# A change to a kernel

A Trainium2 kernel in raw Bass. Each change is traced through the code before it is run; then its result is given, and at the end why.

## The inputs

From the reference program:

~~~python
kernel_name = 'mk_seq_preln_d1_jaxref_r4_7795d9'
~~~

The reference program's inputs, by name, type and shape:

~~~text
L0_attn_x: float32 [16, 512, 256]
L0_attn_mask: int32 [2, 512]
L0_attn_Wq: float32 [256, 256]
L0_attn_Wk: float32 [256, 256]
L0_attn_Wv: float32 [256, 256]
L0_attn_gq: float32 [16]
L0_attn_bq: float32 [16]
L0_attn_gk: float32 [16]
L0_attn_bk: float32 [16]
L0_attn_Wo: float32 [256, 256]
L0_attn_bo: float32 [256]
L0_ffn_w_ln1: float32 [256]
L0_ffn_Wq: float32 [256, 1024]
L0_ffn_Wkva: float32 [256, 64]
L0_ffn_Wkvb: float32 [32, 512]
L0_ffn_Wo: float32 [1024, 256]
L0_ffn_w_ln2: float32 [256]
L0_ffn_Wgate: float32 [256, 8]
L0_ffn_expert_bias: float32 [8]
L0_ffn_Wg: float32 [8, 256, 128]
L0_ffn_Wu: float32 [8, 256, 128]
L0_ffn_Wd: float32 [8, 128, 256]
L0_ffn_sWg: float32 [1, 256, 128]
L0_ffn_sWu: float32 [1, 256, 128]
L0_ffn_sWd: float32 [1, 128, 256]
~~~

## The kernel

This version passes the check below. Parts that the changes do not touch are left out, as marked.

~~~python
from contextlib import ExitStack
import numpy as np
import concourse.bass as bass
from concourse import mybir
F32 = mybir.dt.float32
F32R = mybir.dt.float32r
BF16 = mybir.dt.bfloat16
ALU = mybir.AluOpType
ACT = mybir.ActivationFunctionType
AX = mybir.AxisListType
P = 128
NB, L, C = 16, 512, 256
NT = L // P
KC = C // P
H = 16
D = C // H
HP = 32
G = 4
NG = H // G
M = 1
NM = G // M
SPLITS = 6
SLOTS = 8
SD = SPLITS * D
R = 32
DK = 2 * R
E, I = 8, 128
# ... lines 28 to 33 stand in the diff
    return ACT_COPIES[n % len(ACT_COPIES)]
def act_count(n):
    return sum(acts(i) for i in range(n))
ACT_BLOCKS = act_count(BLOCKS)
DVE_BLOCKS = BLOCKS - ACT_BLOCKS
ORDER = (0, 1, 2, 3)
def tile_of(u):
# ... lines 41 to 46 stand in the diff
    def at(self, b, n):
        return b * self.per_batch + (self.before + n)
# ... lines 49 to 52 left out
def _build(nc, ctx, dram):
    base = (nc.sbuf_base + 63) // 64 * 64
    place = [base]
    def at(name, shape, dt, offset):
        return nc.alloc_sbuf_tensor_at(name, shape, dt, offset=offset)
# ... lines 58 to 62 left out
    def new(name, shape, dt):
        x = at(name, shape, dt, place[0])
        place[0] += size(shape, dt)
        return x
# ... lines 67 to 73 left out
    wgate = new("wgate", [P, 2, KC, E], F32R)
# ... lines 75 to 80 stand in the diff
    gam = new("gam", [P, 2, D], F32)
# ... lines 82 to 90 left out
    squares = new("squares", [P, NT], F32)
# ... lines 92 to 98 stand in the diff
    lmax = new("lmax", [P, NT], F32)
# ... lines 100 to 116 left out
    place[0] += 4096
    o1h = at("o1h", [P, KC, L], F32R, region_x)
    o1l = at("o1l", [P, KC, L], F32R, region_x + 4096)
# ... lines 120 to 126 stand in the diff
    hidh = at("hidh", [P, 2, L], F32R, region_q + 8192)
    hidl = at("hidl", [P, 2, L], F32R, region_q + 12288)
    lgt = at("lgt", [P, L], F32, region_q + 16384)
    region_p = place[0]
# ... lines 131 to 136 stand in the diff
    stk = at("stk", [P, 2, 2 * H, SLOTS, D], BF16, o + 12288)
    sqs = at("sqs", [P, NT, C], F32, o)
    kf = at("kf", [P, L], F32, o)
# ... lines 140 to 145 left out
    va = new("va", [P, NT, H, HP], F32)
    khh = new("khh", [P, L], F32R)
    kll = new("kll", [P, L], F32R)
# ... lines 149 to 157 stand in the diff
    r_woa = new("r_woa", [P, KC, C], F32)
# ... lines 159 to 171 left out
    scores = ctx.enter_context(nc.psum_tensor("scores", [P, 4, 512], F32))
    bank = [scores[:, i] for i in range(4)]
    bank += [ctx.enter_context(nc.psum_tensor(f"bank{i}", [P, 512], F32))[:, :] for i in range(4, 8)]
    def sem(name):
        return ctx.enter_context(nc.semaphore(name))
# ... lines 177 to 197 left out
    root_ready = Signal(sem("root_ready"), NT)
# ... lines 199 to 205 stand in the diff
    stackt_act = Signal(sem("stackt_act"), 2 * NT)
    stackt_dve = Signal(sem("stackt_dve"), 2 * NT)
# ... lines 208 to 219 left out
    ql_ready = Signal(sem("ql_ready"), 2 * NT)
# ... lines 221 to 237 stand in the diff
    outt_psum = Signal(sem("outt_psum"), NG)
    rs1_ready = Signal(sem("rs1_ready"), NG)
    otok_ready = Signal(sem("otok_ready"), NG)
    o1_psum = Signal(sem("o1_psum"), KC)
    o1h_ready = Signal(sem("o1h_ready"), KC)
    o1l_ready = Signal(sem("o1l_ready"), KC)
# ... lines 244 to 266 left out
    class Chain:
# ... lines 268 to 274 left out
        def link(self, ins):
            self.n += 1
            ins.then_inc(self.sem, 1)
# ... lines 278 to 287 stand in the diff
    TOKEN_BANK = (2, 4, 4)
# ... lines 289 to 296 left out
    def _(sp):
        def load(dst, src):
            sp.dma_start(dst, src).then_inc(raw_loaded, 16)
            n_raw[0] += 16
# ... lines 301 to 316 left out
        load(r_d[:, 0], dram["swd"][0])
        load(r_d[:, 1:NE], dram["wd"].rearrange("e i c -> i e c"))
        load(r_gate[:, :, :], dram["wgate"].rearrange("(k p) e -> p k e", p=P))
# ... lines 320 to 325 stand in the diff
        load(coskt[R:2 * R], dram["cos_t"])
        load(coskt[2 * R:3 * R], dram["sin_t"])
        for n, (g_, b_) in enumerate((("gq", "bq"), ("gk", "bk"))):
            load(gam[:, n], dram[g_].rearrange("(o d) -> o d", o=1).to_broadcast([P, D]))
            load(bet[:, n], dram[b_].rearrange("(o d) -> o d", o=1).to_broadcast([P, D]))
        load(bo[:, :], dram["bo"].rearrange("(o d) -> o d", o=1).to_broadcast([P, C]))
        load(ebias[:, :], dram["ebias"].rearrange("(o d) -> o d", o=1).to_broadcast([P, E]))
        load(r_woa[:, :, :], dram["wo1t"].rearrange("(k p) n -> p k n", p=P))
# ... lines 334 to 344 stand in the diff
    @block.gpsimd
    def _(pool):
# ... lines 347 to 349 left out
        nc.gpsimd.memset(va[:, :, :, :], 0.0).then_inc(va_zeroed, 1)
        pool.wait_ge(va_zeroed, 1)
        nc.gpsimd.memset(va[:, :, :, D], 1.0).then_inc(va_zeroed, 1)
# ... lines 353 to 356 left out
        def spread_sums(b):
            for g in range(NG):
# ... lines 359 to 362 left out
                nc.gpsimd.tensor_copy(rexp[:, :, :, :], rsum[:, g * NT:(g + 1) * NT].unsqueeze(3).to_broadcast([P, NT, G, HP])).then_inc(rexp_ready.sem, 1)
# ... lines 364 to 366 left out
                nc.gpsimd.tensor_tensor(otl[:, g], onm[:, :], oth[:, g].bitcast(F32), ALU.subtract).then_inc(otl_ready.sem, 1)
        root(0, 0, 0, 1)
        def sequence(b, last):
            chain.start(b)
            pool.wait_ge(xn_ready.sem, xn_ready.at(b, NT))
# ... lines 372 to 378 stand in the diff
                y, y2, w = rq[:, s, 0], rq[:, s, 1], rq[:, s, 2]
# ... lines 380 to 391 left out
                nc.gpsimd.tensor_tensor(v, v, bet[:, :, :].unsqueeze(2).to_broadcast([P, 2, H, D]), ALU.add).then_inc(qhat_ready.sem, 1)
# ... lines 393 to 424 left out
    def _(pe):
        mm = nc.tensor.matmul
# ... lines 427 to 456 left out
        def project_v(b, t):
            if t == 0:
                pe.wait_ge(down_added.sem, down_added.at(b, 0))
            for m, (x_, w_) in enumerate(TERMS):
                for k in range(KC):
                    ins = mm(bank[4 + t][:, 0:C], XT[x_][:, k, t * P:(t + 1) * P], wqkv[:, w_, k, 2 * C:3 * C],
                             start=m == 0 and k == 0, stop=m == 2 and k == KC - 1)
            ins.then_inc(v_psum.sem, 1)
# ... lines 465 to 471 stand in the diff
                    copied = stackt_dve if quad % 2 else stackt_act
                    pe.wait_ge(copied.sem, copied.at(b, (n - 4) // 2 + 1))
                else:
                    pe.wait_ge(v_ready.sem, v_ready.at(b, quad + 1))
                out = bank[4 + quad].bitcast(BF16)
                for i in range(8):
# ... lines 478 to 531 stand in the diff
        def project_first(b, k):
            for t in range(NT):
                if t == 0:
                    pe.wait_ge(o1h_ready.sem, o1h_ready.at(b, k + 1))
                    pe.wait_ge(o1l_ready.sem, o1l_ready.at(b, k + 1))
                for m, (x_, w_) in enumerate(TERMS):
                    ins = mm(bank[t][:, 0:C], (o1h, o1l)[x_][:, k, t * P:(t + 1) * P], woa[:, w_, k],
                             start=m == 0 and k == 0, stop=m == 2 and k == KC - 1)
                if k == KC - 1:
                    ins.then_inc(y_psum.sem, 1)
        def transpose_sums(b, g):
            pe.wait_ge(rexp_ready.sem, rexp_ready.at(b, g + 1))
            if g > 0:
                pe.wait_ge(onm_ready.sem, onm_ready.at(b, g))
# ... lines 546 to 580 stand in the diff
                    if t == 0:
                        pe.wait_ge(oth_ready.sem, oth_ready.at(b, g + 1))
                        pe.wait_ge(otl_ready.sem, otl_ready.at(b, g + 1))
                    for m, (x_, w_) in enumerate(TERMS):
                        ins = mm(bank[t][:, 0:C], (oth, otl)[x_][:, g, t * P:(t + 1) * P], wob[:, w_, g],
                                 start=m == 0 and g == 0, stop=m == 2 and g == NG - 1)
                if g == NG - 1:
                    ins.then_inc(y_psum.sem, 1)
# ... lines 589 to 641 left out
        def sequence(b, last):
# ... lines 643 to 648 left out
            for t in range(NT):
# ... lines 650 to 656 stand in the diff
# ... lines 657 to 670 left out
# ... lines 671 to 677 stand in the diff
# ... lines 678 to 699 left out
    def _(act):
        chain = Chain(act, act_link, ACT_LINKS)
        def copy(out, in_, **k):
            return nc.scalar.activation(out, in_, ACT.Copy, **k)
        act.wait_ge(raw_loaded, n_raw[0])
        for raw, w, gains in SPLIT:
            if gains:
                act.wait_ge(scaled, gains)
            copy(w[:, 0], raw[tuple([slice(None)] * len(raw.shape))]).then_inc(hi_ready, 1)
        act.preload_act_table_set("natural_log_exp_and_others")
        def split_tokens(b, stage):
            for k in range(KC):
                act.wait_ge(xt_psum.sem, xt_psum.at(b, stage * KC + k + 1))
                copy(xth[:, k], bank[TOKEN_BANK[stage] + k][:, :]).then_inc(xth_ready.sem, 1)
        def copy_stack(b, t):
# ... lines 715 to 742 stand in the diff
            act.wait_ge(o1_psum.sem, o1_psum.at(b, k + 1))
            copy(o1h[:, k], bank[7][:, :]).then_inc(o1h_ready.sem, 1)
# ... lines 745 to 774 stand in the diff
                t = step - 1
                if 0 <= t < NT:
# ... lines 777 to 781 left out
                    nc.scalar.activation(rq[:, s, 0], lnv[:, s], ACT.Exp, scale=-0.5).then_inc(root_ready.sem, 1)
# ... lines 783 to 790 left out
                if 0 <= t < NT:
                    act.wait_ge(v_psum.sem, v_psum.at(b, t + 1))
                    copy(va[:, t, :, 0:D], bank[4 + t][:, 0:C].rearrange("p (h d) -> p h d", h=H)).then_inc(v_ready.sem, 1)
                t = step - 2
                if 0 <= t < NT:
# ... lines 796 to 801 left out
                    copy(stk[:, s, 0:H, 0:3], qv.to_broadcast([P, H, 3, D]))
                    copy(stk[:, s, H:2 * H, 0:4:3], kv.to_broadcast([P, H, 2, D]))
# ... lines 804 to 810 stand in the diff
# ... lines 811 to 814 left out
                if n < 2 * NT:
# ... lines 816 to 819 left out
                    copy(qf[:, s, :, 0:R], bank[n % 4].rearrange("p (h d) -> p h d", h=8)[:, :, 0:R]).then_inc(nope_ready.sem, 1)
                if 1 <= n <= 2 * NT:
# ... lines 822 to 825 left out
                    copy(stq[:, (n - 1) % 2, :, 0], qf[:, (n - 1) % 2]).then_inc(qh_ready.sem, 1)
                if n == KV_STEP:
                    act.wait_ge(kv_psum.sem, kv_psum.at(b, 1))
                    copy(kf[0:3 * R], bank[6][0:3 * R]).then_inc(kv_copied.sem, 1)
                if n == KV_STEP + 5:
                    act.wait_ge(kf_ready.sem, kf_ready.at(b, 1))
                    copy(khh[0:DK], kf[0:DK])
                    copy(khh[DK:2 * DK], kf[0:DK]).then_inc(khh_ready.sem, 1)
# ... lines 834 to 840 stand in the diff
            split_tokens(b, 2)
            act.wait_ge(gatet_psum.sem, gatet_psum.at(b, 1))
            copy(lgt[0:E], bank[3][0:E, :]).then_inc(gatet_copied.sem, 1)
            act.wait_ge(logits_ready.sem, logits_ready.at(b, 1))
            nc.scalar.activation(pexp[:, :, :], lsh[:, :, :], ACT.Exp).then_inc(pexp_ready.sem, 1)
            for e in range(NE):
# ... lines 847 to 852 left out
                copy(hidh[:, s], hid[:, s]).then_inc(hidh_ready.sem, 1)
# ... lines 854 to 862 left out
    def _(dve):
        chain = Chain(dve, dve_link, DVE_LINKS)
        tt, ts, stt = nc.vector.tensor_tensor, nc.vector.tensor_scalar, nc.vector.scalar_tensor_tensor
# ... lines 866 to 868 left out
        nc.vector.reduce_sum(r_sum[:, :, :], r_qkv[:, :, 0:2 * C].rearrange("p k (h d) -> p k h d", d=D), axis=AX.X).then_inc(centred, 1)
# ... lines 870 to 897 left out
        for n, (raw, w, _) in enumerate(SPLIT):
            dve.wait_ge(hi_ready, n + 1)
            raw_ = raw[tuple([slice(None)] * len(raw.shape))]
            tt(flat(w[:, 1]), flat(raw_), flat(w[:, 0]).bitcast(F32), ALU.subtract).then_inc(weights_ready, 1)
# ... lines 902 to 909 left out
        def split_tokens(b, stage):
            for k in range(KC):
                dve.wait_ge(xth_ready.sem, xth_ready.at(b, stage * KC + k + 1))
                tt(xtl[:, k], bank[TOKEN_BANK[stage] + k][:, :], xth[:, k].bitcast(F32), ALU.subtract).then_inc(xtl_ready.sem, 1)
        def copy_stack(b, t):
# ... lines 915 to 939 stand in the diff
            out = bank[7].rearrange("p (t h d) -> p t h d", t=NT, h=G)
            nc.vector.reciprocal(rs1[:, :, :], out[:, :, :, D]).then_inc(rs1_ready.sem, 1)
            dve.wait_ge(rs1_ready.sem, rs1_ready.at(b, g + 1))
            tt(otok[:, :, g * G * D:(g + 1) * G * D].rearrange("p t (h d) -> p t h d", h=G), out[:, :, :, 0:D],
               rs1[:, :, :].unsqueeze(3).to_broadcast([P, NT, G, D]), ALU.mult).then_inc(otok_ready.sem, 1)
        def low_first(b, k):
            dve.wait_ge(o1h_ready.sem, o1h_ready.at(b, k + 1))
# ... lines 947 to 978 stand in the diff
        def add_out(b, a, to, residual):
            for t in range(NT + 1):
                if t < NT:
                    dve.wait_ge(y_psum.sem, y_psum.at(b, a * NT + t + 1))
                    tt(to[:, t], bank[t][:, 0:C], residual[:, t], ALU.add).then_inc(y_added.sem, 1)
# ... lines 984 to 995 left out
        def first_norm(b, t):
            if t == 0:
                dve.wait_ge(rstd_ready.sem, rstd_ready.at(b, 1))
            ts(xn[:, t], x_in[:, t], mv[:, 0, t, 0:1], rstd[:, 0, 0, t:t + 1], ALU.subtract, ALU.mult).then_inc(xn_ready.sem, 1)
        def sequence(b, last):
            chain.start(b)
            for step in range(NT + 3):
# ... lines 1003 to 1009 left out
                if 0 <= t < NT:
                    s = t % 2
                    dve.wait_ge(rq_ready.sem, rq_ready.at(b, t + 1))
                    tt(qn[:, s].rearrange("p (h d) -> p h d", d=D), bank[t].rearrange("p (h d) -> p h d", d=D),
                       rq[:, s, 3].unsqueeze(2).to_broadcast([P, 2 * H, D]), ALU.mult).then_inc(qn_ready.sem, 1)
                if t == 0:
# ... lines 1016 to 1018 left out
                    tt(v, v, bet[:, :, :].unsqueeze(2).to_broadcast([P, 2, H, D]), ALU.add).then_inc(qhat_ready.sem, 1)
                t = step - 2
                if 0 <= t < NT:
# ... lines 1022 to 1026 left out
                    chain.link(nc.vector.tensor_copy(stk[:, s, H:2 * H, 1:5:3], rv[:, H:2 * H].unsqueeze(2).to_broadcast([P, H, 2, D])))
                    tt(stk[:, s, 0:H, 5], rv[:, 0:H], stk[:, s, 0:H, 3], ALU.subtract)
# ... lines 1029 to 1035 stand in the diff
            ts(var[:, 1, 1], mv[:, 1, :, 1], 1.0 + EPS, EPS * EPS, ALU.mult, ALU.add).then_inc(var_ready.sem, 1)
            ts(var[:, 1, 0], mv[:, 1, :, 1], EPS, None, ALU.add).then_inc(var_ready.sem, 1)
            dve.wait_ge(rstd_ready.sem, rstd_ready.at(b, 2))
            for t in range(NT):
                ts(xn[:, t], x1[:, t], mv[:, 1, t, 0:1], rstd[:, 1, 1, t:t + 1], ALU.subtract, ALU.mult).then_inc(xn_ready.sem, 1)
# ... lines 1041 to 1044 left out
            for n in range(2 * NT + 3):
                if n >= 3:
                    copy_q(b, n - 3)
                if n < 2 * NT:
# ... lines 1049 to 1055 left out
                    tt(tb[:, s, :, 1:R:2], qv[:, :, R:DK:2], sinq[:, t:t + 1, 1:R:2].to_broadcast([P, 8, R // 2]), ALU.mult).then_inc(rot_ready.sem, 1)
                if 1 <= n <= 2 * NT:
# ... lines 1058 to 1064 stand in the diff
            dve.wait_ge(rstd_ready.sem, rstd_ready.at(b, 4))
# ... lines 1066 to 1073 left out
            tt(lsh[:, :, :], lg[:, :, :], lmax[:, :].unsqueeze(2).to_broadcast([P, NT, E]), ALU.add).then_inc(logits_ready.sem, 1)
# ... lines 1075 to 1087 left out
            for e in range(NE + 1):
                s = e % 2
                if e < NE:
                    dve.wait_ge(silu_ready.sem, silu_ready.at(b, e + 1))
                    tt(hid[:, s], bank[2 * s + 1][:, :], sg[:, s], ALU.mult).then_inc(hid_ready.sem, 1)
# ... lines 1093 to 1095 left out
                    tt(hidl[:, s], hid[:, s], hidh[:, s].bitcast(F32), ALU.subtract).then_inc(hidl_ready.sem, 1)
# ... lines 1097 to 1131 left out
def kernel(**inputs):
# ... lines 1133 to 1142 left out
    ones = np.ones((P, P), np.float32)
    arrays = {
# ... lines 1145 to 1153 left out
        "wg": a["ffn_Wg"], "wu": a["ffn_Wu"], "wd": a["ffn_Wd"],
# ... lines 1155 to 1160 stand in the diff
    nc = bacc.Bacc("TRN2", target_bir_lowering=False, num_devices=1, dynamic_dma_scratch_size=1024)
    dram = {}
    for name, v in arrays.items():
        dram[name] = nc.dram_tensor(f"in_{name}", v.shape, mybir.dt.from_np(v.dtype), kind="ExternalInput").ap()
    dram["x"] = dram["x_rows"].rearrange("(n l) c -> n l c", l=L)
    dram["out"] = nc.dram_tensor("out_rows", (NB * L, C), F32, kind="ExternalOutput").ap()
# ... lines 1167 to 1169 left out
~~~

## The check

Each version is built for the chip and then run in the instruction-level simulator with its race detector on. The run must end, and the outputs must be finite and agree with the reference within bounds. A version can fail by a data race, a semaphore race, a deadlock, NaN or inf, wrong values, a read of memory that it has not written, or a refusal by the build. The simulator fills memory that was never written with NaN and refuses most reads of bytes that still belong to an earlier tile.

## Change 1, to the kernel above

~~~diff
--- before.py
+++ after.py
@@ -28,6 +28,10 @@
 NE = E + 1
 EPS = 1e-5
 UNITS = NG * NT
+FILLS = 11
+CHUNKS = 10
+S_RING, ST_RING, PAIRS = 3, 3, 3
+FILL_AT = ((0, 1), (2, 3), (4, 5), (6, 7), (8,), (9,), (10,), (), (), ())
 BLOCKS = NG * NT * (NT + 1) // 2
 ACT_COPIES = tuple(n in (2, 5, 8) for n in range(NT * (NT + 1) // 2))
 def acts(n):
@@ -41,6 +45,12 @@
     return ORDER[u % NT]
 def first_block(u):
     return u // NT * NT * (NT + 1) // 2 + sum(j + 1 for j in ORDER[:u % NT])
+def fill(f):
+    if f == 0:
+        return 0, (0, 1, 2, 3)
+    if f < 3:
+        return 1, (2 * f - 2, 2 * f - 1)
+    return (2, (f - 3,)) if f < 7 else (3, (f - 7,))
 class Signal:
     def __init__(self, sem, per_batch, before=0):
         self.sem, self.per_batch, self.before = sem, per_batch, before
@@ -75,6 +85,7 @@
     ident = new("ident", [P, P], F32)
     ident16 = new("ident16", [P, P], BF16)
     mask16 = new("mask16", [P, P], BF16)
+    maskt16 = new("maskt16", [P, P], BF16)
     cosq = new("cosq", [P, NT, R], F32)
     sinq = new("sinq", [P, NT, R], F32)
     coskt = new("coskt", [P, L], F32)
@@ -92,7 +103,10 @@
     ssq = new("ssq", [P, 2, 2 * H], F32)
     lnv = new("lnv", [P, 2, 2 * H], F32)
     rq = new("rq", [P, 2, 4, 2 * H], F32)
-    negmax = new("negmax", [P, 2, UNITS, G], F32)
+    negmax = new("negmax", [P, UNITS, G], F32)
+    nm1 = new("nm1", [P, NG, G, NT], F32)
+    nms = new("nms", [P, 2, 2, G * NT], BF16)
+    nmt = new("nmt", [2 * G * NT, 2, P], BF16)
     sums = new("sums", [P, UNITS, G], F32)
     rsum = new("rsum", [P, UNITS, G], F32)
     lg = new("lg", [P, NT, E], F32)
@@ -120,7 +134,7 @@
     oth = at("oth", [P, NG, L], F32R, region_x)
     otl = at("otl", [P, NG, L], F32R, region_x + 8192)
     region_q = place[0]
-    qkt = new("qkt", [SD, 2 * H, L], BF16)
+    qkt = new("qkt", [P, 2 * H, L], BF16)
     qt = at("qt", [P, H, L], F32R, region_q)
     sg = at("sg", [P, 2, L], F32, region_q)
     hid = at("hid", [P, 2, L], F32, region_q + 4096)
@@ -131,6 +145,7 @@
     prob = new("prob", [P, 2, G, L], F32)
     probt = new("probt", [P, 2, NT, L], F32)
     o = region_p
+    pt1 = at("pt1", [P, PAIRS, 5, L], F32, o)
     sq = at("sq", [P, 2, 2 * C], F32, o)
     qn = at("qn", [P, 2, 2 * C], F32, o + 4096)
     res1 = at("res1", [P, 2, 2 * C], F32, o + 8192)
@@ -149,9 +164,9 @@
     vb = new("vb", [P, NT, R], F32)
     osb = new("osb", [P, L], F32)
     onm = new("onm", [P, L], F32)
+    rexp = at("rexp", [P, NT, G, HP], F32, place[0])
     otok = new("otok", [P, NT, C], F32)
     rs1 = new("rs1", [P, NT, G], F32)
-    rexp = new("rexp", [P, NT, G, HP], F32)
     assert place[0] <= nc.sbuf_usable_end, place[0]
     place[0] = arena
     r_qkv = new("r_qkv", [P, KC, 3 * C], F32)
@@ -199,7 +214,7 @@
     rq_ready = Signal(sem("rq_ready"), NT)
     qn_ready = Signal(sem("qn_ready"), NT)
     qhat_ready = Signal(sem("qhat_ready"), NT)
-    pad_ready = Signal(sem("pad_ready"), 2)
+    pad_ready = Signal(sem("pad_ready"), 4)
     part1_ready = Signal(sem("part1_ready"), NT)
     stack_ready = Signal(sem("stack_ready"), NT)
     stackt_psum = Signal(sem("stackt_psum"), 4 * NT)
@@ -221,17 +236,27 @@
     qt_psum = Signal(sem("qt_psum"), 4 * NT)
     qt_act = Signal(sem("qt_act"), 2 * NT)
     qt_dve = Signal(sem("qt_dve"), 2 * NT)
-    s_psum = Signal(sem("s_psum"), 2 * NM * UNITS)
-    negmax_ready = Signal(sem("negmax_ready"), 2 * NM * UNITS)
-    prob_ready = Signal(sem("prob_ready"), 2 * G * UNITS)
-    probt_psum = Signal(sem("probt_psum"), 2 * BLOCKS)
-    probt_act = Signal(sem("probt_act"), 2 * ACT_BLOCKS)
-    probt_dve = Signal(sem("probt_dve"), 2 * DVE_BLOCKS)
-    pv_done = Signal(sem("pv_done"), 2 * UNITS)
+    s1_psum = Signal(sem("s1_psum"), NG * FILLS)
+    max1_ready = Signal(sem("max1_ready"), NG * FILLS)
+    nms_ready = Signal(sem("nms_ready"), 2 * NG)
+    nmt_psum = Signal(sem("nmt_psum"), NG)
+    nmt_copied = Signal(sem("nmt_copied"), NG)
+    rows_moved = Signal(sem("rows_moved"), 2 * 16 * NG)
+    st1_psum = Signal(sem("st1_psum"), NG * CHUNKS)
+    exp1_ready = Signal(sem("exp1_ready"), NG * CHUNKS)
+    pv1_done = Signal(sem("pv1_done"), NG)
+    osb1_ready = Signal(sem("osb1_ready"), NG)
+    s_psum = Signal(sem("s_psum"), NM * UNITS)
+    negmax_ready = Signal(sem("negmax_ready"), NM * UNITS)
+    prob_ready = Signal(sem("prob_ready"), G * UNITS)
+    probt_psum = Signal(sem("probt_psum"), BLOCKS)
+    probt_act = Signal(sem("probt_act"), ACT_BLOCKS)
+    probt_dve = Signal(sem("probt_dve"), DVE_BLOCKS)
+    pv_done = Signal(sem("pv_done"), UNITS)
     rsum_ready = Signal(sem("rsum_ready"), NG)
     rexp_ready = Signal(sem("rexp_ready"), NG)
     rsumt_psum = Signal(sem("rsumt_psum"), NG)
-    osb_ready = Signal(sem("osb_ready"), 2 * NG)
+    osb_ready = Signal(sem("osb_ready"), NG)
     onm_ready = Signal(sem("onm_ready"), NG)
     oth_ready = Signal(sem("oth_ready"), NG)
     otl_ready = Signal(sem("otl_ready"), NG)
@@ -278,10 +303,10 @@
             self.eng.wait_ge(self.sem, self.b * self.per_batch + ((self.before or 0) + self.n))
         def end(self, last):
             assert self.n == self.per_batch - (self.before if last else 0), (self.n, self.per_batch)
-    def block_copied(b, a, n):
+    def block_copied(b, n):
         if acts(n):
-            return probt_act.sem, probt_act.at(b, a * ACT_BLOCKS + act_count(n + 1))
-        return probt_dve.sem, probt_dve.at(b, a * DVE_BLOCKS + n + 1 - act_count(n + 1))
+            return probt_act.sem, probt_act.at(b, act_count(n + 1))
+        return probt_dve.sem, probt_dve.at(b, n + 1 - act_count(n + 1))
     XT = (xth, xtl)
     EARLY = (1, 0, 1, 2)
     KV_STEP = 0
@@ -320,6 +345,7 @@
         load(ident[:, :], dram["ident"])
         load(ident16[:, :], dram["ident16"])
         load(mask16[:, :], dram["mask16"])
+        load(maskt16[:, :], dram["maskt16"])
         load(below[:, :, :], dram["below"].rearrange("(o e) f -> o e f", o=1).to_broadcast([P, E, E]))
         load(cosq[:, :, :], dram["cos"].rearrange("(t p) r -> p t r", p=P))
         load(sinq[:, :, :], dram["sin"].rearrange("(t p) r -> p t r", p=P))
@@ -334,11 +360,20 @@
         sp.sem_inc(out_stored.sem, 16)
         sp.wait_ge(weights_ready, len(SPLIT))
         sp.dma_start(x_in[:, :, :], dram["x"][0].rearrange("(t p) c -> p t c", p=P)).then_inc(x_loaded.sem, 16)
+        def move_rows(b):
+            for g in range(NG):
+                sp.wait_ge(nmt_copied.sem, nmt_copied.at(b, g + 1))
+                for part in range(2):
+                    row = SD + part
+                    sp.dma_start(qkt[row:row + 1, g * G:(g + 1) * G, :].rearrange("o h (j q) -> o (h j) q", j=NT),
+                                 nmt[part * G * NT:(part + 1) * G * NT, g % 2]).then_inc(rows_moved.sem, 16)
         with sp.Fori(0, NB - 1) as b:
+            move_rows(b)
             sp.wait_ge(y_added.sem, y_added.at(b, NT))
             sp.dma_start(x_in[:, :, :], dram["x_rows"][bass.ds(b * L + L, L)].rearrange("(t p) c -> p t c", p=P)).then_inc(x_loaded.sem, 16)
             sp.wait_ge(down_added.sem, down_added.at(b, NE))
             sp.dma_start(dram["out"][bass.ds(b * L, L)].rearrange("(t p) c -> p t c", p=P), x1[:, :, :]).then_inc(out_stored.sem, 16)
+        move_rows(NB - 1)
         sp.wait_ge(down_added.sem, down_added.at(NB - 1, NE))
         sp.dma_start(dram["out"][(NB - 1) * L:NB * L].rearrange("(t p) c -> p t c", p=P), x1[:, :, :]).then_inc(out_stored.sem, 16)
         sp.wait_ge(out_stored.sem, 16 * (NB + 1))
@@ -372,7 +407,8 @@
             for t in range(NT):
                 nc.gpsimd.tensor_tensor(x_in[:, t], x_in[:, t], bo[:, :], ALU.add).then_inc(xb_ready.sem, 1)
             for s in range(2):
-                nc.gpsimd.memset(stk[:, s, :, SPLITS:SLOTS], 0.0).then_inc(pad_ready.sem, 1)
+                nc.gpsimd.memset(stk[:, s, 0:H, SPLITS:SLOTS], 0.0).then_inc(pad_ready.sem, 1)
+                nc.gpsimd.memset(stk[:, s, H:2 * H, SPLITS:SLOTS], 1.0).then_inc(pad_ready.sem, 1)
             for t in range(NT):
                 s = t % 2
                 pool.wait_ge(root_ready.sem, root_ready.at(b, t + 1))
@@ -465,7 +501,7 @@
         def transpose_stack(b, t):
             pe.wait_ge(stack_ready.sem, stack_ready.at(b, t + 1))
             if t < 2:
-                pe.wait_ge(pad_ready.sem, pad_ready.at(b, t + 1))
+                pe.wait_ge(pad_ready.sem, pad_ready.at(b, 2 * t + 2))
             for quad in range(4):
                 n = 4 * t + quad
                 if n >= 4:
@@ -478,54 +514,135 @@
                     ins = nc.tensor.transpose(out[:, i * P:(i + 1) * P],
                                               stk[:, t % 2, quad * 8 + i].rearrange("p s d -> p (s d)"), ident16[:, :])
                 ins.then_inc(stackt_psum.sem, 1)
-        def score(b, a, u, part):
+        def score_first(b, g, f):
+            j, heads = fill(f)
+            n = g * FILLS + f
+            keys = (j + 1) * P
+            out = bank[n % S_RING]
+            if n >= S_RING:
+                pe.wait_ge(max1_ready.sem, max1_ready.at(b, n - S_RING + 1))
+            for i, q in enumerate(heads):
+                h = g * G + q
+                mm(out[:, i * keys:(i + 1) * keys], qkt[0:SD, h, j * P:(j + 1) * P], qkt[0:SD, H + h, 0:keys], start=i == 0, stop=False)
+            r = len(heads)
+            diag = out[:, 0:r * keys].rearrange("p (r k) -> p r k", r=r)[:, :, keys - P:keys]
+            mm(diag, ident16[:, :], mask16[:, :].unsqueeze(1).to_broadcast([P, r, P]), start=False, stop=True).then_inc(s1_psum.sem, 1)
+        def transpose_max(b, g):
+            pe.wait_ge(nms_ready.sem, nms_ready.at(b, 2 * g + 2))
+            if g >= 2:
+                pe.wait_ge(otok_ready.sem, otok_ready.at(b, g - 1))
+            nc.tensor.transpose(bank[7].bitcast(BF16)[0:2 * G * NT, 0:P], nms[:, g % 2].rearrange("p a c -> p (a c)"),
+                                ident16[:, :]).then_inc(nmt_psum.sem, 1)
+        def score_keys(b, g, c):
+            pair, kind = divmod(c, 5)
+            m = g * CHUNKS + c
+            out = bank[S_RING + m % ST_RING]
+            if c == 0:
+                pe.wait_ge(rows_moved.sem, rows_moved.at(b, 2 * 16 * (g + 1)))
+            if m >= ST_RING:
+                pe.wait_ge(exp1_ready.sem, exp1_ready.at(b, m - ST_RING + 1))
+            h = g * G + 2 * pair
+            blocks = out.rearrange("p (r k) -> p r k", r=NT)
+            def keys(h, i):
+                return qkt[:, H + h, i * P:(i + 1) * P]
+            if kind < 2:
+                mm(out[:, :], keys(h + kind, 0), qkt[:, h + kind, :], start=True, stop=False)
+                diag = blocks[:, 0:1]
+            elif kind < 4:
+                mm(out[:, 0:3 * P], keys(h + kind - 2, 1), qkt[:, h + kind - 2, P:L], start=True, stop=False)
+                mm(out[:, 3 * P:L], keys(h + kind - 2, 3), qkt[:, h + kind - 2, 3 * P:L], start=False, stop=False)
+                diag = blocks[:, 0:4:3]
+            else:
+                mm(out[:, 0:2 * P], keys(h, 2), qkt[:, h, 2 * P:L], start=True, stop=False)
+                mm(out[:, 2 * P:L], keys(h + 1, 2), qkt[:, h + 1, 2 * P:L], start=False, stop=False)
+                diag = blocks[:, 0:4:2]
+            r = diag.shape[1]
+            mm(diag, ident16[:, :], maskt16[:, :].unsqueeze(1).to_broadcast([P, r, P]), start=False, stop=True).then_inc(st1_psum.sem, 1)
+        def weigh_first(b, g, i):
+            if i == 0:
+                pe.wait_ge(exp1_ready.sem, exp1_ready.at(b, (g + 1) * CHUNKS))
+                if g > 0:
+                    pe.wait_ge(osb1_ready.sem, osb1_ready.at(b, g))
+            for q in range(G):
+                p = pt1[:, (2 * g + q // 2) % PAIRS]
+                e = q % 2
+                prob_ = (p[:, e, :], p[:, 2 + e, 0:3 * P], p[:, 4, e * 2 * P:(e + 1) * 2 * P], p[:, 2 + e, 3 * P:L])[i]
+                ins = mm(bank[6][q * HP:(q + 1) * HP, i * P:L], va[:, i, g * G + q], prob_, start=i == 0, stop=i == NT - 1)
+            if i == NT - 1:
+                ins.then_inc(pv1_done.sem, 1)
+        def attend_first(b):
+            for f in range(FILLS):
+                score_first(b, 0, f)
+            transpose_max(b, 0)
+            for g in range(NG):
+                for c in range(CHUNKS):
+                    score_keys(b, g, c)
+                    if g + 1 < NG:
+                        for f in FILL_AT[c]:
+                            score_first(b, g + 1, f)
+                    if g > 0 and c in (2, 3):
+                        weigh_first(b, g - 1, 2 * c - 4)
+                        weigh_first(b, g - 1, 2 * c - 3)
+                    if g == 3 and c == 2:
+                        transpose_tok(b, 0)
+                    if g > 0 and c == 6:
+                        transpose_out(b, g - 1)
+                    if g + 1 < NG and c == 8:
+                        transpose_max(b, g + 1)
+            for i in range(NT):
+                weigh_first(b, NG - 1, i)
+            project_first(b, 0)
+            transpose_out(b, NG - 1)
+            transpose_tok(b, 1)
+            project_first(b, 1)
+        def score(b, u, part):
             g, j = u // NT, tile_of(u)
             n = (j + 1) * P
+            m = max(n, 2 * P)
             for q in range(M * part, M * part + M):
                 h = g * G + q
                 if u > 0:
-                    pe.wait_ge(prob_ready.sem, prob_ready.at(b, (a * UNITS + u - 1) * G + q + 1))
-                if a == 0:
-                    mm(bank[q][:, 0:n], qkt[:, h, j * P:(j + 1) * P], qkt[:, H + h, 0:n], start=True, stop=False)
-                else:
-                    m = max(n, 2 * P)
-                    tok = qt[:, h, j * P:(j + 1) * P]
-                    mm(bank[q][:, 0:m], tok, khh[:, 0:m], start=True, stop=False)
-                    mm(bank[q][:, 0:m], tok, kll[:, 0:m], start=False, stop=False)
+                    pe.wait_ge(prob_ready.sem, prob_ready.at(b, (u - 1) * G + q + 1))
+                tok = qt[:, h, j * P:(j + 1) * P]
+                mm(bank[q][:, 0:m], tok, khh[:, 0:m], start=True, stop=False)
+                mm(bank[q][:, 0:m], tok, kll[:, 0:m], start=False, stop=False)
                 ins = mm(bank[q][:, n - P:n], ident16[:, :], mask16[:, :], start=False, stop=True)
             ins.then_inc(s_psum.sem, 1)
-        def transpose_prob(b, a, u, blocks):
+        def transpose_prob(b, u, blocks):
             if 0 in blocks:
-                pe.wait_ge(prob_ready.sem, prob_ready.at(b, (a * UNITS + u + 1) * G))
+                pe.wait_ge(prob_ready.sem, prob_ready.at(b, (u + 1) * G))
             for i in blocks:
                 n = first_block(u) + i
                 if n >= 2:
-                    pe.wait_ge(*block_copied(b, a, n - 2))
+                    pe.wait_ge(*block_copied(b, n - 2))
                 for q in range(G):
                     ins = nc.tensor.transpose(bank[4 + n % 2][:, q * P:(q + 1) * P], prob[:, u % 2, q, i * P:(i + 1) * P], ident[:, :])
                 ins.then_inc(probt_psum.sem, 1)
-        def weigh_values(b, a, u):
+        def weigh_values(b, u):
             g, j = u // NT, tile_of(u)
             if u % NT == 0 and g > 0:
-                pe.wait_ge(osb_ready.sem, osb_ready.at(b, a * NG + g))
+                pe.wait_ge(osb_ready.sem, osb_ready.at(b, g))
             for i in range(j + 1):
-                pe.wait_ge(*block_copied(b, a, first_block(u) + i))
+                pe.wait_ge(*block_copied(b, first_block(u) + i))
                 for q in range(G):
-                    val = va[:, i, g * G + q] if a == 0 else vb[:, i]
-                    ins = mm(bank[6][q * HP:(q + 1) * HP, j * P:(j + 1) * P], val, probt[:, u % 2, i, q * P:(q + 1) * P],
+                    ins = mm(bank[6][q * HP:(q + 1) * HP, j * P:(j + 1) * P], vb[:, i], probt[:, u % 2, i, q * P:(q + 1) * P],
                              start=i == 0, stop=i == j)
             ins.then_inc(pv_done.sem, 1)
         def transpose_out(b, g):
-            pe.wait_ge(osb_ready.sem, osb_ready.at(b, g + 1))
-            if g > 0:
+            pe.wait_ge(osb1_ready.sem, osb1_ready.at(b, g + 1))
+            if g < 2:
+                pe.wait_ge(nmt_copied.sem, nmt_copied.at(b, g + 2))
+            elif g == 2:
+                pe.wait_ge(o1l_ready.sem, o1l_ready.at(b, 1))
+            else:
                 pe.wait_ge(otok_ready.sem, otok_ready.at(b, g))
-            if g == NG - 2:
-                pe.wait_ge(o1l_ready.sem, o1l_ready.at(b, 1))
             for j in range(NT):
                 ins = nc.tensor.transpose(bank[7][:, j * P:(j + 1) * P], osb[:, j * P:(j + 1) * P], ident[:, :])
             ins.then_inc(outt_psum.sem, 1)
         def transpose_tok(b, k):
             pe.wait_ge(otok_ready.sem, otok_ready.at(b, 2 * k + 2))
+            if k == 0:
+                pe.wait_ge(nmt_copied.sem, nmt_copied.at(b, NG))
             for t in range(NT):
                 ins = nc.tensor.transpose(bank[7][:, t * P:(t + 1) * P], otok[:, t, k * P:(k + 1) * P], ident[:, :])
             ins.then_inc(o1_psum.sem, 1)
@@ -546,35 +663,24 @@
             for j in range(NT):
                 ins = nc.tensor.transpose(bank[7][:, ORDER[j] * P:(ORDER[j] + 1) * P], rexp[:, j].rearrange("p q r -> p (q r)"), ident[:, :])
             ins.then_inc(rsumt_psum.sem, 1)
-        def attend(b, a):
+        def attend(b):
             for part in range(NM):
-                score(b, a, 0, part)
+                score(b, 0, part)
             for u in range(UNITS):
                 if u + 1 < UNITS:
                     for part in range(NM):
-                        score(b, a, u + 1, part)
+                        score(b, u + 1, part)
                 early = EARLY[tile_of(u)]
-                transpose_prob(b, a, u, range(early))
+                transpose_prob(b, u, range(early))
                 if u > 0:
-                    weigh_values(b, a, u - 1)
-                    if a == 1 and u % NT == 0:
+                    weigh_values(b, u - 1)
+                    if u % NT == 0:
                         transpose_sums(b, u // NT - 1)
-                    if a == 0 and u % NT == 2 and u > NT:
-                        transpose_out(b, u // NT - 1)
-                    if a == 0 and u == 3 * NT:
-                        transpose_tok(b, 0)
-                transpose_prob(b, a, u, range(early, tile_of(u) + 1))
-            if a == 1:
-                transpose_sums(b, NG - 1)
-            weigh_values(b, a, UNITS - 1)
-            if a == 0:
-                project_first(b, 0)
-                transpose_out(b, NG - 1)
-                transpose_tok(b, 1)
-                project_first(b, 1)
-            else:
-                project_out(b, range(NG - 2))
-                project_out(b, range(NG - 2, NG))
+                transpose_prob(b, u, range(early, tile_of(u) + 1))
+            transpose_sums(b, NG - 1)
+            weigh_values(b, UNITS - 1)
+            project_out(b, range(NG - 2))
+            project_out(b, range(NG - 2, NG))
         def project_out(b, groups):
             for t in range(NT):
                 for g in groups:
@@ -650,7 +756,7 @@
                 transpose_stack(b, t)
             pe.wait_ge(stackt_act.sem, stackt_act.at(b, 2 * NT))
             pe.wait_ge(stackt_dve.sem, stackt_dve.at(b, 2 * NT))
-            attend(b, 0)
+            attend_first(b)
             transpose_tokens(b, 1)
             hi_split(b, 1)
             for n in range(2 * NT):
@@ -671,7 +777,7 @@
             pe.wait_ge(qt_dve.sem, qt_dve.at(b, 2 * NT))
             pe.wait_ge(kll_ready.sem, kll_ready.at(b, 1))
             pe.wait_ge(vb_ready.sem, vb_ready.at(b, 1))
-            attend(b, 1)
+            attend(b)
             transpose_tokens(b, 2)
             hi_split(b, 2)
             for m, (x_, w_) in enumerate(TERMS):
@@ -715,28 +821,47 @@
             for quad in (0, 2):
                 act.wait_ge(stackt_psum.sem, stackt_psum.at(b, 4 * t + quad + 1))
                 copy(qkt[:, quad * 8:(quad + 1) * 8, t * P:(t + 1) * P],
-                     bank[4 + quad].bitcast(BF16)[0:SD].rearrange("p (h t) -> p h t", h=8)).then_inc(stackt_act.sem, 1)
-        def exps(b, a, u, part):
+                     bank[4 + quad].bitcast(BF16).rearrange("p (h t) -> p h t", h=8)).then_inc(stackt_act.sem, 1)
+        def exp_first(b, g, c):
+            m = g * CHUNKS + c
+            pair = 2 * g + c // 5
+            act.wait_ge(st1_psum.sem, st1_psum.at(b, m + 1))
+            if pair >= PAIRS:
+                act.wait_ge(pv1_done.sem, pv1_done.at(b, (pair - PAIRS) // 2 + 1))
+            nc.scalar.activation(pt1[:, pair % PAIRS, c % 5], bank[S_RING + m % ST_RING][:, :], ACT.Exp).then_inc(exp1_ready.sem, 1)
+        def copy_out_first(b, g):
+            act.wait_ge(pv1_done.sem, pv1_done.at(b, g + 1))
+            if g > 0:
+                act.wait_ge(outt_psum.sem, outt_psum.at(b, g))
+            copy(osb[:, :], bank[6][:, :]).then_inc(osb1_ready.sem, 1)
+        def attend_first(b):
+            for g in range(NG):
+                for c in range(CHUNKS):
+                    exp_first(b, g, c)
+                    if g > 0 and c == 4:
+                        copy_out_first(b, g - 1)
+                    if g == 3 and c == 2:
+                        split_first(b, 0)
+            copy_out_first(b, NG - 1)
+            split_first(b, 1)
+        def exps(b, u, part):
             j = tile_of(u)
             n = (j + 1) * P
-            act.wait_ge(negmax_ready.sem, negmax_ready.at(b, (a * UNITS + u) * NM + part + 1))
+            act.wait_ge(negmax_ready.sem, negmax_ready.at(b, u * NM + part + 1))
             if u >= 2:
-                act.wait_ge(probt_psum.sem, probt_psum.at(b, a * BLOCKS + first_block(u - 1)))
+                act.wait_ge(probt_psum.sem, probt_psum.at(b, first_block(u - 1)))
             for q in range(M * part, M * part + M):
-                row_sums = {"accum_out": sums[:, u, q:q + 1]} if a == 1 else {}
-                nc.scalar.activation(prob[:, u % 2, q, 0:n], bank[q][:, 0:n], ACT.Exp, bias=negmax[:, a, u, q:q + 1],
-                                     **row_sums).then_inc(prob_ready.sem, 1)
-        def copy_block(b, a, u, i):
+                nc.scalar.activation(prob[:, u % 2, q, 0:n], bank[q][:, 0:n], ACT.Exp, bias=negmax[:, u, q:q + 1],
+                                     accum_out=sums[:, u, q:q + 1]).then_inc(prob_ready.sem, 1)
+        def copy_block(b, u, i):
             n = first_block(u) + i
-            act.wait_ge(probt_psum.sem, probt_psum.at(b, a * BLOCKS + n + 1))
+            act.wait_ge(probt_psum.sem, probt_psum.at(b, n + 1))
             if u >= 2:
-                act.wait_ge(pv_done.sem, pv_done.at(b, a * UNITS + u - 1))
+                act.wait_ge(pv_done.sem, pv_done.at(b, u - 1))
             copy(probt[:, u % 2, i], bank[4 + n % 2][:, :]).then_inc(probt_act.sem, 1)
-        def copy_out(b, a, g):
-            act.wait_ge(pv_done.sem, pv_done.at(b, a * UNITS + (g + 1) * NT))
-            if a == 0 and g > 0:
-                act.wait_ge(outt_psum.sem, outt_psum.at(b, g))
-            if a == 1 and g > 0:
+        def copy_out(b, g):
+            act.wait_ge(pv_done.sem, pv_done.at(b, (g + 1) * NT))
+            if g > 0:
                 act.wait_ge(onm_ready.sem, onm_ready.at(b, g))
             copy(osb[:, :], bank[6][:, :]).then_inc(osb_ready.sem, 1)
         def split_first(b, k):
@@ -745,30 +870,25 @@
         def split_out(b, g):
             act.wait_ge(onm_ready.sem, onm_ready.at(b, g + 1))
             copy(oth[:, g], onm[:, :]).then_inc(oth_ready.sem, 1)
-        def attend(b, a):
+        def attend(b):
             for u in range(UNITS + 1):
                 mine = []
                 if u < UNITS:
                     for part in range(NM // 2):
-                        exps(b, a, u, part)
+                        exps(b, u, part)
                 if u % NT == 1 and u > NT:
-                    copy_out(b, a, u // NT - 1)
+                    copy_out(b, u // NT - 1)
                 if 0 < u <= UNITS:
                     mine = [i for i in range(tile_of(u - 1) + 1) if acts(first_block(u - 1) + i)]
                 if u < UNITS:
                     for part in range(NM // 2, NM):
-                        exps(b, a, u, part)
+                        exps(b, u, part)
                 for i in mine:
-                    copy_block(b, a, u - 1, i)
-                if a == 1 and u % NT == 2 and u > NT:
+                    copy_block(b, u - 1, i)
+                if u % NT == 2 and u > NT:
                     split_out(b, u // NT - 1)
-                if a == 0 and u == 3 * NT:
-                    split_first(b, 0)
-            copy_out(b, a, NG - 1)
-            if a == 0:
-                split_first(b, 1)
-            else:
-                split_out(b, NG - 1)
+            copy_out(b, NG - 1)
+            split_out(b, NG - 1)
         def sequence(b, last):
             chain.start(b)
             for step in range(NT + 3):
@@ -804,7 +924,7 @@
                     copy(stk[:, s, H:2 * H, 5], kv[:, :, 0]).then_inc(part1_ready.sem, 1)
                 if step >= 3:
                     copy_stack(b, step - 3)
-            attend(b, 0)
+            attend_first(b)
             split_tokens(b, 1)
             for n in range(2 * NT + 3):
                 if n >= 3:
@@ -834,7 +954,7 @@
                 if n == KV_STEP + 4:
                     act.wait_ge(vb_psum.sem, vb_psum.at(b, 1))
                     copy(vb[:, :, :], bank[6][:, 0:NT * R].rearrange("p (t r) -> p t r", t=NT)).then_inc(vb_ready.sem, 1)
-            attend(b, 1)
+            attend(b)
             for t in range(NT):
                 act.wait_ge(y_added.sem, y_added.at(b, NT + t + 1))
                 nc.scalar.activation(sqs[:, t], xp[:, t], ACT.Square, accum_out=squares[:, t:t + 1]).then_inc(squares_ready.sem, 1)
@@ -915,25 +1035,58 @@
             for quad in (1, 3):
                 dve.wait_ge(stackt_psum.sem, stackt_psum.at(b, 4 * t + quad + 1))
                 nc.vector.tensor_copy(qkt[:, quad * 8:(quad + 1) * 8, t * P:(t + 1) * P],
-                                      bank[4 + quad].bitcast(BF16)[0:SD].rearrange("p (h t) -> p h t", h=8)).then_inc(stackt_dve.sem, 1)
+                                      bank[4 + quad].bitcast(BF16).rearrange("p (h t) -> p h t", h=8)).then_inc(stackt_dve.sem, 1)
         def copy_q(b, n):
             m = 2 * n + 1
             dve.wait_ge(qt_psum.sem, qt_psum.at(b, m + 1))
             nc.vector.tensor_copy(qt[:, 4 * (m % 4):4 * (m % 4) + 4, (m // 4) * P:(m // 4 + 1) * P],
                                   bank[(4, 5, 7)[m % 3]].rearrange("p (h t) -> p h t", h=4)).then_inc(qt_dve.sem, 1)
-        def maxima(b, a, u, part):
+        def max_first(b, g, f):
+            j, heads = fill(f)
+            n = g * FILLS + f
+            r, keys = len(heads), (j + 1) * P
+            dve.wait_ge(s1_psum.sem, s1_psum.at(b, n + 1))
+            nc.vector.tensor_reduce(nm1[:, g, heads[0]:heads[0] + r, j], bank[n % S_RING][:, 0:r * keys].rearrange("p (r k) -> p r k", r=r),
+                                    axis=AX.X, op=ALU.max, negate=True).then_inc(max1_ready.sem, 1)
+        def split_max(b, g):
+            dve.wait_ge(max1_ready.sem, max1_ready.at(b, (g + 1) * FILLS))
+            both = nms[:, g % 2]
+            full = nm1[:, g].rearrange("p h j -> p (h j)")
+            nc.vector.tensor_copy(both[:, 0], full).then_inc(nms_ready.sem, 1)
+            dve.wait_ge(nms_ready.sem, nms_ready.at(b, 2 * g + 1))
+            tt(both[:, 1], full, both[:, 0], ALU.subtract).then_inc(nms_ready.sem, 1)
+        def copy_max(b, g):
+            dve.wait_ge(nmt_psum.sem, nmt_psum.at(b, g + 1))
+            if g >= 2:
+                dve.wait_ge(rows_moved.sem, rows_moved.at(b, 2 * 16 * (g - 1)))
+            nc.vector.tensor_copy(nmt[:, g % 2], bank[7].bitcast(BF16)[0:2 * G * NT, 0:P]).then_inc(nmt_copied.sem, 1)
+        def attend_first(b):
+            for g in range(NG + 1):
+                if g < NG:
+                    for f in range(FILLS):
+                        max_first(b, g, f)
+                    split_max(b, g)
+                if g == NG:
+                    low_first(b, 0)
+                if g >= 2:
+                    normalise_first(b, g - 2)
+                if g < NG:
+                    copy_max(b, g)
+            normalise_first(b, NG - 1)
+            low_first(b, 1)
+        def maxima(b, u, part):
             n = (tile_of(u) + 1) * P
-            dve.wait_ge(s_psum.sem, s_psum.at(b, (a * UNITS + u) * NM + part + 1))
-            nc.vector.tensor_reduce(negmax[:, a, u, M * part:M * part + M], scores[:, M * part:M * part + M, 0:n], axis=AX.X,
+            dve.wait_ge(s_psum.sem, s_psum.at(b, u * NM + part + 1))
+            nc.vector.tensor_reduce(negmax[:, u, M * part:M * part + M], scores[:, M * part:M * part + M, 0:n], axis=AX.X,
                                     op=ALU.max, negate=True).then_inc(negmax_ready.sem, 1)
-        def copy_block(b, a, u, i):
+        def copy_block(b, u, i):
             n = first_block(u) + i
-            dve.wait_ge(probt_psum.sem, probt_psum.at(b, a * BLOCKS + n + 1))
+            dve.wait_ge(probt_psum.sem, probt_psum.at(b, n + 1))
             if u >= 2:
-                dve.wait_ge(pv_done.sem, pv_done.at(b, a * UNITS + u - 1))
+                dve.wait_ge(pv_done.sem, pv_done.at(b, u - 1))
             nc.vector.tensor_copy(probt[:, u % 2, i], bank[4 + n % 2][:, :]).then_inc(probt_dve.sem, 1)
         def invert_sums(b, g):
-            dve.wait_ge(prob_ready.sem, prob_ready.at(b, (UNITS + (g + 1) * NT) * G))
+            dve.wait_ge(prob_ready.sem, prob_ready.at(b, (g + 1) * NT * G))
             nc.vector.reciprocal(rsum[:, g * NT:(g + 1) * NT], sums[:, g * NT:(g + 1) * NT]).then_inc(rsum_ready.sem, 1)
         def normalise_first(b, g):
             dve.wait_ge(outt_psum.sem, outt_psum.at(b, g + 1))
@@ -947,32 +1100,24 @@
             tt(o1l[:, k], bank[7][:, :], o1h[:, k].bitcast(F32), ALU.subtract).then_inc(o1l_ready.sem, 1)
         def normalise_out(b, g):
             dve.wait_ge(rsumt_psum.sem, rsumt_psum.at(b, g + 1))
-            dve.wait_ge(osb_ready.sem, osb_ready.at(b, NG + g + 1))
+            dve.wait_ge(osb_ready.sem, osb_ready.at(b, g + 1))
             if g > 0:
                 dve.wait_ge(otl_ready.sem, otl_ready.at(b, g))
             tt(onm[:, :], bank[7][:, :], osb[:, :], ALU.mult).then_inc(onm_ready.sem, 1)
-        def attend(b, a):
+        def attend(b):
             for u in range(UNITS + 1):
                 if u < UNITS:
                     for part in range(NM):
-                        maxima(b, a, u, part)
+                        maxima(b, u, part)
                 mine = []
                 if u > 0:
                     mine = [i for i in range(tile_of(u - 1) + 1) if not acts(first_block(u - 1) + i)]
-                if a == 1 and u > 0 and u % NT == 0:
+                if u > 0 and u % NT == 0:
                     invert_sums(b, u // NT - 1)
                 for i in mine:
-                    copy_block(b, a, u - 1, i)
-                if a == 1 and u % NT == 1 and u > NT:
+                    copy_block(b, u - 1, i)
+                if u % NT == 1 and u > NT:
                     normalise_out(b, u // NT - 1)
-                if a == 0 and u % NT == 2 and u > NT:
-                    normalise_first(b, u // NT - 1)
-                if a == 0 and u == 3 * NT:
-                    low_first(b, 0)
-            if a == 0:
-                normalise_first(b, NG - 1)
-                low_first(b, 1)
-                return
             normalise_out(b, NG - 1)
             dve.wait_ge(oth_ready.sem, oth_ready.at(b, NG))
             tt(otl[:, NG - 1], onm[:, :], oth[:, NG - 1].bitcast(F32), ALU.subtract).then_inc(otl_ready.sem, 1)
@@ -1029,7 +1174,7 @@
                     tt(stk[:, s, H:2 * H, 2], rv[:, H:2 * H], stk[:, s, H:2 * H, 1], ALU.subtract).then_inc(stack_ready.sem, 1)
                 if step >= 3:
                     copy_stack(b, step - 3)
-            attend(b, 0)
+            attend_first(b)
             dve.wait_ge(xb_ready.sem, xb_ready.at(b, NT))
             dve.wait_ge(out_stored.sem, out_stored.at(b, 16))
             add_out(b, 0, x1, x_in)
@@ -1058,7 +1203,7 @@
                     dve.wait_ge(qh_ready.sem, qh_ready.at(b, n))
                     s = (n - 1) % 2
                     tt(stq[:, s, :, 1], qf[:, s], stq[:, s, :, 0].bitcast(F32), ALU.subtract).then_inc(ql_ready.sem, 1)
-            attend(b, 1)
+            attend(b)
             add_out(b, 1, xp, xp)
             dve.wait_ge(squares_ready.sem, squares_ready.at(b, NT))
             ts(var[:, 2, 0], squares[:, :], 1.0 / C, EPS, ALU.mult, ALU.add).then_inc(var_ready.sem, 1)
@@ -1155,6 +1300,7 @@
         "swg": a["ffn_sWg"], "swu": a["ffn_sWu"], "swd": a["ffn_sWd"],
         "ident": np.eye(P, dtype=np.float32), "ident16": np.eye(P, dtype=ml_dtypes.bfloat16),
         "mask16": (np.triu(ones, 1) * np.float32(-1e30)).astype(ml_dtypes.bfloat16),
+        "maskt16": (np.tril(ones, -1) * np.float32(-1e30)).astype(ml_dtypes.bfloat16),
         "below": np.tril(np.ones((E, E), np.float32), -1),
         "cos": f(cos), "sin": f(sin * sign), "cos_t": f(cos.T), "sin_t": f(sin.T),
     }
~~~

### Trace

Step 1. The hunks in order.
- Constants FILLS=11, CHUNKS=10, rings of 3, `FILL_AT`, and `fill(f)`.
- New SBUF: `maskt16`, `nm1`, `nms`, `nmt`. `negmax` is halved, `qkt` grows from SD=96 to 128 partitions, `pt1` aliases region_p, and `rexp` aliases `otok`.
- `pad_ready` goes to 4 per batch. Ten signals are added, and the pass 2 signals lose the factor 2.
- SP: loads `maskt16`, and `move_rows` is added.
- Pool: the pad memset is split into 0.0 (q) and 1.0 (k).
- PE: `score_first`, `transpose_max`, `score_keys`, `weigh_first`, `attend_first`, and new waits in `transpose_out` and `transpose_tok`.
- ACT: stack copy of 128 rows, `exp_first`, `copy_out_first`.
- DVE: `max_first`, `split_max`, `copy_max`, `attend_first`.
- Host: `maskt16` array.

Step 2. `fill`: f=0 gives j=0 with four heads, 4*128=512 columns. f=1,2 give j=1 with heads (0,1),(2,3), 2*256. f=3..6 give j=2, 384 columns, and f=7..10 give j=3, 512 columns. All 16 (head, j) pairs are covered and each fits one 2 KiB bank. `FILL_AT` lists 0..10 once, ending at c=6.

Step 3. Space. Growth per partition is 256 (`maskt16`) - 256 (`negmax`) + 256 (`nm1`) + 128 (`nms`) + 512 (`nmt`) - 2048 (`rexp`), which is negative. `pt1` is 3*5*2048=30720 bytes, inside `prob`+`probt`=32768. `qkt` keeps its bytes per partition.

Step 4. Are rows 96..127 of `qkt` written before `score_keys` reads all 128? `stk` slots 6 and 7 land in rows 96..127. Pool writes 0.0 for q and 1.0 for k, and PE waits `pad_ready.at(b, 2 * t + 2)`: 2 for s=0, 4 for s=1, matching the memset order. The transposes yield 128 rows and both copies take all of them. Q rows 98..127 are zero against ones. Rows 96 and 97 carry the negated maximum's high and low parts times 1.0. The rounding left over is the same for every key of a query, so the ratio with column D cancels it.

Step 5. Layout of the move. `nms[:, g % 2]` flattens to column a*16+h*4+j, so transposed row part*16+h*4+j holds the 128 queries of tile j. The destination is `(h j) q` with steps 128 and 1, as h steps 512 = 4*128. The orders agree. All later destination dims stay inside partition 96 or 97, as the Trainium skill's SBUF page demands. Shapes are [1,16,128] against [16,128], equal in elements. Whether the builder insists on equal rank is not shown.

Step 6. `rows_moved` gets 2*16 per group. Could group g+1's increments fill group g's wait? Its DMAs need `nmt_copied` g+2, which needs `transpose_max(b, g + 1)` at PE loop g, c=8, after PE's c=0 wait for 32*(g+1). No two groups are in flight together, and every wait asks for the full sum. The reuse of `nmt` at g=2 waits 32, at g=3 waits 64. Across batches, PE has waited 128 before DVE proceeds.

Step 7. Masks. `maskt16` is below-diagonal -1e30; with keys on partitions, key>query is masked, as required. Kinds 0,1: key block 0, queries 0:512, diagonal block 0. Kinds 2,3: key block 1 in columns 0:384 and block 3 in 384:512, diagonals 0 and 3 (`0:4:3`). Kind 4: key block 2 of two heads, diagonals 0 and 2. The second matmul has start=False on columns whose bits the first start cleared bank-wide, so it overwrites, as the PSUM page states. `score_first` with several heads relies on the same rule.

Step 8. `weigh_first` reads (e,:), (2+e,0:384), (4,e*256..), (2+e,384:512) into columns 0:, 128:, 256:, 384: of bank 6. These match step 7. Start is on i=0 over all 512 columns per quadrant; each head owns one quadrant.

Step 9. `pt1` slots. Pair 3 replaces pair 0 and waits `pv1_done` 1; pair 5 replaces pair 2 (group 1) and waits 2; pair 6 replaces pair 3 and waits 2; pair 7 replaces pair 4 (group 2) and waits 3. Deadlock? `weigh_first(g-1)` runs in loop g at c=2,3; pair 5's exps come at loop 2 c=5, after weigh of group 1. Pair 7's come at loop 3 c=5, after weigh of group 2.

Step 10. Bank 7, in PE order: max0, max1, out0, max2, out1, max3, tok0, out2, out3, tok1.
- max1 over max0: closed through `rows_moved` 32, which follows `copy_max(0)`.
- out0 waits `nmt_copied` 2; max2 waits `otok_ready` 1; out1 waits `nmt_copied` 3; max3 waits `otok_ready` 2.
- tok0 waits `nmt_copied` 4; out2 waits `o1l_ready` 1, which follows the ACT read too; out3 waits `otok_ready` 3; tok1 waits `otok_ready` 4.

DVE order is max(g), split(g), normalise(g-2), copy_max(g). At g=2, normalise(0) needs out0 at loop 1 c=6, and all fills of group 2 were issued by then; max2 at c=8 needs that normalise. At g=4, `low_first(0)` comes before `normalise_first(2)`, while PE issues tok0, then out2. ACT's `split_first(b, 0)` stands at g=3 c=2, right where PE issues tok0. No cycle.

Step 11. Other banks. The score ring is 0..2 and the key ring 3..5. `project_first(b, 0)` writes banks 0..3: bank 3's exps ended by the `exp1_ready` 40 wait, and the maxima by `nmt_copied` 4. Bank 6 reuse waits `osb1_ready.at(b, g)`. `osb` reuse waits `outt_psum` g.

Step 12. Does DMA into rows 96,97 meet PE reads? `score_first` reads `qkt[0:SD]` only; `score_keys` for group g starts after `rows_moved`, and the other groups use other q heads. K heads are not moved.

Step 13. `rexp` over `otok`: Pool writes `rexp` after `rsum_ready`, which follows pass 2 scores issued behind tok1 on PE. The next batch's `otok` write is behind DVE's `rsumt_psum` waits. The first `exp_first` writes over `stk` and `qn` follow `rows_moved`, hence DVE and PE work on them.

Step 14. Pass 2: `invert_sums` waits (g+1)*NT*G and `normalise_out` waits g+1, matching the reduced totals. `block_copied` uses per-batch counts 40 split by engine, and increments agree. SP runs `move_rows` for b=0..14 in the loop, then NB-1. `split_max` waits 2g+1 before reading its own output.

Step 15. No fault was found. The riskiest access is the DMA into `qkt` rows 96 and 97, closed by `pe.wait_ge(rows_moved.sem, rows_moved.at(b, 2 * 16 * (g + 1)))`. What remains is a builder objection to the differing ranks, or some order in left-out lines. The forecast is a pass.

Verdict before the run: it passes the check (chance of passing: 82 in 100).

### Result

The version passed the check.

## Why change 1 passed

A near version was refused by the build:

~~~text
ValueError: I-206: neuron-cc cannot compile the DMA traced at kernel.py:368. Its source access pattern on nmt_81 is [[1, 1], [256, 16], [1, 128]] ([step, count] in elements, after Bass reshaped it to match the other side), starting at element 0. Dim 0 has a step of 1, but dim 0 on SB visits partitions, which are 256 elements apart in this tensor. To stay inside one partition, make that partition dim 0 with a count of 1 and put the steps in later dims, for example tile[p : p + 1, :].rearrange("o (a b) -> o a b", b=...). To visit several partitions, step a multiple of 256 elements, or issue one DMA for each step of dim 0.
[cut]
~~~

From that version to this one:

~~~diff
--- before.py
+++ after.py
@@ -367,5 +367,5 @@
                     row = SD + part
                     sp.dma_start(qkt[row:row + 1, g * G:(g + 1) * G, :].rearrange("o h (j q) -> o (h j) q", j=NT),
-                                 nmt[part * G * NT:(part + 1) * G * NT, g % 2].unsqueeze(0)).then_inc(rows_moved.sem, 16)
+                                 nmt[part * G * NT:(part + 1) * G * NT, g % 2]).then_inc(rows_moved.sem, 16)
         with sp.Fori(0, NB - 1) as b:
             move_rows(b)
~~~

The riskiest place is the source of the row move, where 16 partitions of `nmt` become one partition of `qkt`. The source is `nmt[part * G * NT:(part + 1) * G * NT, g % 2]`, so its dim 0 steps one row of the tensor, 256 elements, 16 times, followed by 128 contiguous elements. The destination's `rearrange("o h (j q) -> o (h j) q", j=NT)` keeps partition 96 or 97 in dim 0 with count 1 and puts the 16 steps of 128 elements in a later dim. Each side therefore takes its partitions from dim 0 alone.

The near version added `.unsqueeze(0)` to the source. The message prints the result as `[[1, 1], [256, 16], [1, 128]]`: dim 0 has count 1, and the partition step of 256 has moved to dim 1. The build refuses it.

The rule comes from the message and from the Trainium skill's DMA page, which says that the DGE takes the partition from dim 0 only and applies later steps inside that partition's row. By that page the near form would mis-address on a chip; not run. The order of the move is held by `pe.wait_ge(rows_moved.sem, rows_moved.at(b, 2 * 16 * (g + 1)))`, since all 32 increments of a group must arrive before `score_keys` reads rows 96 and 97.

The trace in hindsight. The forecast was right. Steps 5 and 6 decided it: the row order, 4*128=512 elements per head, and the full sums of 32 per group recount correctly, as do the `nmt` reuse waits of 32 and 64. Step 5 tested the dim 0 rule only on the destination; the source, where the near version broke, was never put to it. Its doubt whether "the builder insists on equal rank" is settled: the printed source and destination forms build. Step 15's remaining doubt about order in left-out lines is settled for the simulator only.

To carry over. When a DMA turns several SBUF partitions into one row or back, check on both sides that every partition step sits in dim 0 of the access pattern; an added unit dim in front of a multi-partition slice breaks this.
